# A change to a kernel

A Trainium2 kernel in raw Bass. Each change is traced through the code before it is run; then its result is given, and at the end why.

## The inputs

From the reference program:

~~~python
kernel_name = 'mk_early_fusion_d1_tok_img256_r4_c775e1'
~~~

The reference program's inputs, by name, type and shape:

~~~text
x: float32 [16, 1, 96, 96]
txt: float32 [16, 128, 64]
L0_tok_conv_w: float32 [4, 1, 2, 2]
L0_tok_conv_b: float32 [4]
L0_tok_wq: float32 [64, 64]
L0_tok_bq: float32 [64]
L0_tok_wk: float32 [64, 64]
L0_tok_bk: float32 [64]
L0_tok_wv: float32 [64, 64]
L0_tok_bv: float32 [64]
L0_tok_wo: float32 [64, 64]
L0_tok_bo: float32 [64]
L0_attn_base_phases: float32 [2048, 64]
L0_attn_Wk1: float32 [64, 64]
L0_attn_bk1: float32 [64]
L0_attn_Wk2: float32 [64, 32]
L0_attn_bk2: float32 [32]
L0_attn_Wq1: float32 [64, 64]
L0_attn_bq1: float32 [64]
L0_attn_Wq2: float32 [64, 32]
L0_attn_bq2: float32 [32]
L0_attn_Wvc: float32 [64, 64]
L0_attn_bvc: float32 [64]
L0_attn_Wvp: float32 [64, 64]
L0_attn_bvp: float32 [64]
L0_attn_Wg1: float32 [64, 16]
L0_attn_bg1: float32 [16]
L0_attn_Wg2: float32 [16, 2]
L0_attn_bg2: float32 [2]
L0_attn_ln_g: float32 [64]
L0_attn_ln_b: float32 [64]
L0_attn_Wo: float32 [64, 64]
L0_attn_bo: float32 [64]
L0_ffn_Wg: float32 [64, 8]
L0_ffn_bg: float32 [8]
L0_ffn_W1: float32 [8, 64, 256]
L0_ffn_b1: float32 [8, 256]
L0_ffn_W2: float32 [8, 256, 64]
L0_ffn_b2: float32 [8, 64]
~~~

## The kernel

This version passes the check below. Parts that the changes do not touch are left out, as marked.

~~~python
from contextlib import ExitStack
import numpy as np
import concourse.bass as bass
from concourse import mybir
F32 = mybir.dt.float32
F32R = mybir.dt.float32r
ACT = mybir.ActivationFunctionType
ALU = mybir.AluOpType
AX = mybir.AxisListType
B, IMG, D, TXT = 16, 96, 64, 128
CH = 4
PATCH = (IMG // 2) ** 2 // D
SI = CH * PATCH
SC = SI // 2
L = SI + TXT
NP = B // 2
COLS = NP * L
NWIN = COLS // 128
GW = [3, 4, 4, 4, 2]
NG = len(GW)
GC = [128 * sum(GW[:g]) for g in range(NG)]
assert sum(GW) == NWIN
E, HID = 8, 256
MCH = [(m, min(128, L - m)) for m in range(0, L, 128)]
MOFF = [0, L, 2 * L - 128]
MEND = MOFF[2] + L - 256
EPS = 1e-5
WARM_UP = 10
LAST_PAIR = [(GC[g] + 128 * GW[g] - 1) // L for g in range(NG)]
LAST_GROUP = [sum(c < L * (b + 1) for c in GC) - 1 for b in range(NP)]
TWO_PI_1 = 6.28125
TWO_PI_2 = float(np.float32(np.round((2 * np.pi - TWO_PI_1) * 2 ** 22) / 2 ** 22))
TWO_PI_3 = float(np.float32(2 * np.pi - TWO_PI_1 - TWO_PI_2))
ROUND = 1.5 * 2.0 ** 23
PI32 = 3.1415925
COL = {}
# ... lines 37 to 40 left out
NCOL = sum(n for _, n in COL.values())
ROW = {}
for _name, _n in [("bvc", 64), ("bo", 64), ("bg1", 16), ("wg2", 32), ("bg2", 2), ("bg", 8), ("rank", 8)]:
    ROW[_name] = (sum(n for _, n in ROW.values()), _n)
NROW = sum(n for _, n in ROW.values())
SPL = {}
for _name, _n in [("kq1", 128), ("vc", 64), ("vp", 256), ("g1", 16), ("gate", 8)]:
    SPL[_name] = (sum(n for _, n in SPL.values()), _n)
NSPL = sum(n for _, n in SPL.values())
MEM_BANK = [2 + 2 * (b % 2) for b in range(NP)]
VAL_BANK = [0] * NP
REC_BANK = [1] * NP
OUT_BANK = [4, 5]
PAIR_AT = {
    "qkv": (0, 0), "scores": (1, 1), "exps": (1, 4.7), "probs_n": (2, 0.5), "probs_t": (2, 4.5),
    "mix": (3, 3), "tok_out": (4, 4), "hidden": (9, 8), "phases": (10, 7.5), "phase_abs": (11, 0.4),
    "content": (11, 8.5), "values": (15, 8.6), "streams": (16, 0.6),
    "memory": (18, 8), "recall": (20, 7.5),
}
LN1_AT = {
    "h0_t": (5, 2.5), "ln1_stats": (6, 0.2), "ln1_norm": (6, 8.7), "xn_t": (7, 2.7),
    "residual": (7, 6.5), "mix_gate": (8, 6.784), "gate_z": (8, 6.785), "gate_t": (9, 7.6),
    "gate_p": (10, 12.2),
}
FIRST_AT = {
    "combine": (-7, 7.682), "ln2_stats": (-7, 8.2), "ln2_norm": (-6, 9), "norm_s": (-4, 0.7),
    "attn_out": (-4, 8.41), "ln3_stats": (-4, 8.6), "ln3_norm": (-2, 0.7), "xn2_t": (-1, 0.7),
    "route": (-1, 4.204), "route_t": (0, 10.2), "weights_t": (1, 8.5),
}
LATER_AT = {
    "combine": (-10, 10.6), "ln2_stats": (-10, 12), "ln2_norm": (-8, 0.05), "norm_s": (-7, 5.5),
    "attn_out": (-7, 10.2), "ln3_stats": (-7, 12), "ln3_norm": (-6, 11.4), "xn2_t": (-4, 10.2),
    "route": (-4, 10.998), "route_t": (-2, 0.3), "weights_t": (-2, 10.1),
}
EXPERT_AT = {
    "expert": (0, 10), "expert_out": (1, 10.5),
}
TRIG_AT = [
    (18, 1), (18, 1.1), (19, 19.372), (19, 20), (20, 20), (21, 20), (22, 20.53), (23, 20),
]
EXPERTS = 28
LN1_SHIFT = [0, 0, 0, 0, 0]
SHIFT = [0, 1, 1, 1, 1]
WARM = [
    (10, 9.5, 2), (12, 9.5, 2), (13, 9.5, 2), (14, 9.5, 2), (15, 9.5, 2), (17, 9.5, 2), (27, 0.5, 4),
    (28, 10.05, 6),
]
def make_plan():
    plan = [(slot, order, "keep_warm", n) for slot, order, n in WARM]
    plan.append((12, 0.6, "bias_t", 0))
    for b in range(NP):
        plan += [(slot + b, order, stage, b) for stage, (slot, order) in PAIR_AT.items()]
    plan += [(slot, order, "trig", b) for b, (slot, order) in enumerate(TRIG_AT)]
    for g in range(NG):
        plan += [(slot + LAST_PAIR[g] + LN1_SHIFT[g], order, stage, g) for stage, (slot, order) in LN1_AT.items()]
        start = EXPERTS + E * g
        steps = FIRST_AT if g == 0 else LATER_AT
        plan += [(slot + start + SHIFT[g], order, stage, g) for stage, (slot, order) in steps.items()]
        for e in range(E):
            plan += [(slot + start + e, order, stage, E * g + e) for stage, (slot, order) in EXPERT_AT.items()]
        plan.append((start + E + 1, 10.7, "finish", g))
    return [(stage, i) for _, _, stage, i in sorted(plan)]
PLAN = make_plan()
def fusion_block(nc, x_a, x_b, cols_d, tokw_d, phase_d, rows_d, attw_d, spl_d, txt_d, const_d, w1_d,
                 w2_d, b2_d, sel_d, out):
    with ExitStack() as ctx:
        def sb(name, shape, dt=F32):
            return ctx.enter_context(nc.sbuf_tensor(name, shape, dt))
        def sem(name):
            return ctx.enter_context(nc.semaphore(name))
# ... lines 111 to 114 left out
        ident = sb("ident", [128, 128])
        mask = sb("mask", [128, MEND])
# ... lines 117 to 125 left out
        phase = sb("phase", [128, 2, L])
        turns = sb("turns", [128, L])
        turn_p = sb("turn_p", [128, 2, L])
        turn_n = sb("turn_n", [128, 2, L])
# ... lines 130 to 134 left out
        featf = flat[:, 1152:2304].rearrange("p (b s) -> p b s", b=NP)
        early = sb("early", [128, 2 * NP * SI])
        qs = early[:, 0:NP * SI].rearrange("p (b s) -> p b s", b=NP)
        ks = early[:, NP * SI:2 * NP * SI].rearrange("p (b s) -> p b s", b=NP)
# ... lines 139 to 143 left out
        probs_t = early_p[:, 8 * SI:].rearrange("p (n h s) -> p n h s", n=2, h=2)
        mem = early_p[:, 0:4 * MEND].rearrange("p (n h s) -> p n h s", n=2, h=2)
# ... lines 146 to 154 left out
        xt = sb("xt", [128, COLS])
# ... lines 156 to 164 left out
        trig = sb("trig", [128, 2, COLS])
        vc = sb("vc", [128, NP, 384])
# ... lines 167 to 183 left out
        dl = sb("dl", [128, NG, 8])
        tl = sb("tl", [128, NG, 8])
        wsp = sb("wsp", [128, 4, 16])
        wt = sb("wt", [16, 2, 512])
        scaled = vs[:, :, :].rearrange("p (n a) c -> p n (a c)", n=2)
        acc = sb("acc", [128, 2, 512])
        b2_col = sb("b2_col", [128, E])
        wide = sb("wide", [128, 2, E, 512])
        rows_of = [nc.dram_tensor(f"rows_of{g}", [16, 128 * GW[g]], F32, kind="Internal").ap() for g in range(NG)]
        ps = ctx.enter_context(nc.psum_tensor("ps", [128, 8, 512], F32))
        ld = {n: sem("ld_" + n) for n in ("pixa", "pixb", "cols", "tokw", "phase", "rows", "attw", "spl",
                                          "txt", "ident", "mask", "w1", "w2", "b2", "diag")}
        S = {n: sem(n) for n in (
            "conv", "qk_mm", "v_mm", "qk_sb", "v_sb", "score_mm", "rowmax", "exps", "rowinv", "pnorm",
            "pt_mm", "pt_v", "pt_a", "mix_mm", "mix_sb", "tok_mm", "h0_sb",
            "ht_mm", "h0t", "xt_mm", "xt_sb", "mg_mm", "mg_z", "mg_t", "mg_p", "res_bo", "res_1",
            "zeros", "hid_mm", "hid_sb", "vp_mm", "vp_used", "vc_mm", "vc_sb", "ph_mm", "ph_sb",
            "ph_abs", "trig_sb", "cum_sb", "pos_sb", "reduced", "base_abs", "base_trig", "base_n", "consts",
# ... lines 202 to 211 left out
        def col(name, i=0, lo=0, hi=128):
            c = COL[name][0] + i
            return cols[lo:hi, c:c + 1]
        def row(name):
            a, n = ROW[name]
            return rows[:, a:a + n]
        def spl_cols(name):
            a, n = SPL[name]
            return spl_d[:, a:a + n]
        def diag(tile):
            return tile[:, :, :].rearrange("p h d -> p (h d)")
        def blocks(ap, width=64):
            return ap.rearrange("p (k d) -> p k d", d=width)
        def spread(ap, n, width=64):
            return ap.unsqueeze(2).to_broadcast([128, n, width])
        def over(ap, n):
            return ap.unsqueeze(1).to_broadcast([128, n, ap.shape[-1]])
        def nb(g):
            return 2 * GW[g]
        def cut(g):
            return slice(GC[g], GC[g] + 128 * GW[g])
        def added(g, e):
            return (E - 1) * g + e
        def xt_steps(g):
            return [range(w, min(w + 2, GW[g])) for w in range(0, GW[g], 2)]
        XT_DONE = [sum(len(xt_steps(k)) for k in range(g + 1)) for g in range(NG)]
        NXT = XT_DONE[-1]
        BLK_BEFORE = [sum(nb(k) for k in range(g)) for g in range(NG)]
        block = ctx.enter_context(nc.Block())
        @block.sync
        def _(sp):
# ... lines 243 to 248 left out
            for h in range(2):
                r = slice(64 * h, 64 * h + 64)
                sp.dma_start(vp_w[r, :], spl_cols("vp")[r, 128 * h:128 * h + 128]).then_inc(ld["diag"], 16)
                sp.dma_start(vc_w[r, h, :], spl_cols("vc")[r, :]).then_inc(ld["diag"], 16)
                sp.dma_start(g1_w[r, h, :], spl_cols("g1")[r, :]).then_inc(ld["diag"], 16)
                sp.dma_start(gate_w[r, h, :], spl_cols("gate")[r, :]).then_inc(ld["diag"], 16)
            sp.dma_start(attw[:, :], attw_d).then_inc(ld["attw"], 16)
            sp.dma_start(mask[:, :], const_d[:, 128:]).then_inc(ld["mask"], 16)
            sp.dma_start(w1[:, :], w1_d).then_inc(ld["w1"], 16)
            sp.dma_start(w2[:, :, :], w2_d).then_inc(ld["w2"], 16)
            sp.dma_start(b2[:, :], b2_d[0:16, :]).then_inc(ld["b2"], 16)
            def spread_weights(g):
                n = 128 * GW[g]
                sp.wait_ge(S["wt_sb"], g + 1)
                sp.dma_start(rows_of[g], wt[:, g % 2, 0:n]).then_inc(S["rows_out"], 16)
                if g >= 2:
                    sp.wait_ge(S["scaled_sb"], E * (g - 1))
                sp.wait_ge(S["rows_out"], 16 * (g + 1))
                for q in range(E // 2):
                    for h in range(2):
                        src = rows_of[g][8 * h + 2 * q:8 * h + 2 * q + 2, :].unsqueeze(0).to_broadcast([64, 2, n])
                        sp.dma_start(wide[64 * h:64 * h + 64, g % 2, 2 * q:2 * q + 2, 0:n], src)\
                            .then_inc(wide_ld[q], 16)
# ... lines 272 to 282 left out
        def _(pool):
            steps = [0]
            def link(ins):
                steps[0] += 1
                ins.then_inc(S["pchain"], 1)
                pool.wait_ge(S["pchain"], steps[0])
            link(pool.memset(ones[:, :], 1.0))
            pool.memset(ones[:, L:L + 1], 0.0).then_inc(S["consts"], 1)
            link(pool.memset(minus_half[:, :], -0.5))
            link(pool.memset(vc_w[:, :, :], 0.0))
            link(pool.memset(g1_w[:, :, :], 0.0))
            pool.memset(gate_w[:, :, :], 0.0).then_inc(S["zeros"], 1)
            pool.wait_ge(S["base_trig"], 1)
            pool.tensor_tensor(turn_n[:, :, :], turn_p[:, :, :], over(phase[:, 1, :], 2), ALU.mult)\
                .then_inc(S["base_n"], 1)
            pool.wait_ge(S["base_n"], 1)
            def root(kind, g):
                pool.wait_ge(var_ok[kind], g + 1)
                pool.tensor_tensor(rstd[:, kind, g % 2, 0:nb(g)], vare[:, kind, g % 2, 0:nb(g)],
                                   minus_half[:, 0:nb(g)], ALU.pow).then_inc(rstd_ok[kind], 1)
            for stage, i in PLAN:
                if stage == "ln1_stats":
                    root(0, i)
                elif stage == "residual":
                    pool.wait_ge(ld["rows"], 16)
                    pool.wait_ge(xn_ok[0], i + 1)
                    pool.tensor_tensor(blocks(res[:, cut(i)]), blocks(res[:, cut(i)]),
                                       over(row("bo"), nb(i)), ALU.add).then_inc(S["res_bo"], 1)
                    pool.wait_ge(S["res_bo"], i + 1)
                    pool.tensor_tensor(res[:, cut(i)], res[:, cut(i)], xn[:, i % 2, 0:128 * GW[i]],
                                       ALU.add).then_inc(S["res_1"], 1)
# ... lines 314 to 330 left out
        def _(act):
# ... lines 332 to 336 left out
            for v in range(2):
                act.wait_ge(ld["pixa" if v == 0 else "pixb"], 16)
                for c in range(CH):
                    act.activation(feat[:, 4 * v:4 * v + 4, c, :], pix[:, v, 0, :].rearrange("p (b s) -> p b s", b=4),
                                   ACT.Identity, scale=col("conv_w", 4 * c), bias=col("conv_b", c))\
                        .then_inc(S["tap0"], 1)
                if v == 0:
                    act.wait_ge(S["reduced"], 1)
                    act.activation(turn_p[:, 1, :], phase[:, 0, :], ACT.Sin)
                    act.activation(turns[:, :], phase[:, 0, :], ACT.Abs).then_inc(S["base_abs"], 1)
                    act.wait_ge(S["base_abs"], 1)
                    act.activation(turn_p[:, 0, :], turns[:, :], ACT.Sin, scale=-1.0, bias=col("half_pi"))\
                        .then_inc(S["base_trig"], 1)
            for stage, i in PLAN:
                if stage == "qkv":
                    act.wait_ge(S["v_mm"], i + 1)
                    if i >= 4:
                        act.wait_ge(S["mix_mm"], i - 3)
                    act.activation(vs[0:SC, i % 4, :], ps[0:SC, 1, 0:256], ACT.Copy).then_inc(S["v_sb"], 1)
                elif stage == "exps":
                    act.wait_ge(S["rowmax"], i + 1)
                    for k in range(4):
                        ins = act.activation(probs[0:SC, i % 2, k, :],
                                             ps[0:SC, 2 + 2 * (i % 2) + k // 2, SI * (k % 2):SI * (k % 2) + SI],
                                             ACT.Exp, bias=negmax[0:SC, i % 2, k:k + 1],
                                             accum_out=rsum[0:SC, i % 2, k:k + 1])
                    ins.then_inc(S["exps"], 1)
                elif stage == "probs_t":
                    act.wait_ge(S["pt_mm"], i + 1)
                    act.activation(probs_t[0:SC, i % 2, 1, :], ps[0:SC, 3 + 2 * (i % 2), 0:2 * SI], ACT.Copy)\
                        .then_inc(S["pt_a"], 1)
                elif stage == "mix":
                    act.wait_ge(S["mix_mm"], i + 1)
                    act.activation(mixed[:, i % 2, :], ps[:, 7, 0:SI], ACT.Identity, bias=col("bv"))\
                        .then_inc(S["mix_sb"], 1)
                elif stage == "tok_out":
                    act.wait_ge(S["tok_mm"], i + 1)
                    act.activation(h0s[:, i, 0:SI], ps[:, 6, 0:SI], ACT.Identity, bias=col("bo"))\
                        .then_inc(S["h0_sb"], 1)
# ... lines 376 to 425 left out
                elif stage == "weights_t":
                    act.wait_ge(S["wt_mm"], i + 1)
                    if i >= 2:
                        act.wait_ge(S["rows_out"], 16 * (i - 1))
                    act.activation(wt[:, i % 2, 0:128 * GW[i]], ps[0:16, 6, 0:128 * GW[i]], ACT.Copy)\
                        .then_inc(S["wt_sb"], 1)
                elif stage == "expert":
                    g = i // E
# ... lines 434 to 443 left out
        def _(dve):
            steps = [0]
            def link(ins):
                steps[0] += 1
                ins.then_inc(S["vchain"], 1)
                dve.wait_ge(S["vchain"], steps[0])
            dve.wait_ge(ld["phase"], 16)
            raw = phase[:, 0, :]
            link(dve.tensor_scalar(turns[:, :], raw, float(1 / (2 * np.pi)), ROUND, ALU.mult, ALU.add))
            link(dve.tensor_scalar(turns[:, :], turns[:, :], ROUND, None, ALU.subtract))
            for part in (TWO_PI_1, TWO_PI_2, TWO_PI_3):
                link(dve.scalar_tensor_tensor(out=raw, in0=turns[:, :], scalar=-part, in1=raw,
                                              op0=ALU.mult, op1=ALU.add))
            dve.tensor_scalar(raw, raw, PI32, -PI32, ALU.min, ALU.max).then_inc(S["reduced"], 1)
            dve.wait_ge(ld["cols"], 16)
            dve.wait_ge(ld["pixa"], 16)
            def conv_tap(v, tap):
                for c in range(CH):
                    if tap == 1:
                        dve.wait_ge(S["tap0"], 4 * v + c + 1)
                    else:
                        dve.wait_ge(S["conv"], 12 * v + 4 * (tap - 2) + c + 1)
                    o = feat[:, 4 * v:4 * v + 4, c, :]
                    dve.scalar_tensor_tensor(out=o, in0=pix[:, v, tap, :].rearrange("p (b s) -> p b s", b=4),
                                             scalar=col("conv_w", 4 * c + tap), in1=o, op0=ALU.mult, op1=ALU.add)\
                        .then_inc(S["conv"], 1)
            for tap in range(1, 4):
                conv_tap(0, tap)
            def mixer_weights():
                dve.wait_ge(ld["rows"], 16)
                wg2 = row("wg2").rearrange("p (a k) -> p a k", a=2)
                dve.tensor_tensor(gd[:, :], wg2[:, 0, :], wg2[:, 1, :], ALU.subtract)
                link(dve.tensor_tensor(gb[:, :], row("bg2")[:, 0:1], row("bg2")[:, 1:2], ALU.subtract))
# ... lines 477 to 494 left out
            def normalise(kind, g, dst):
                n = nb(g)
                dve.wait_ge(rstd_ok[kind], g + 1)
                dve.wait_ge(centred[kind], g + 1)
                return dve.tensor_tensor(blocks(dst[:, 0:64 * n]), blocks(dst[:, 0:64 * n]),
                                         spread(rstd[:, kind, g % 2, 0:n], n), ALU.mult)
            def pick(n, values, one_hot, best):
                link(dve.tensor_reduce(best, values, AX.X, ALU.max))
                link(dve.tensor_tensor(eq[:, 0:n, :], values, spread(best, n, 8), ALU.is_equal))
                link(dve.tensor_tensor(eq[:, 0:n, :], eq[:, 0:n, :], over(row("rank"), n), ALU.mult))
                link(dve.tensor_reduce(top[:, 3, 0:n], eq[:, 0:n, :], AX.X, ALU.max))
                link(dve.tensor_tensor(one_hot, eq[:, 0:n, :], spread(top[:, 3, 0:n], n, 8), ALU.is_equal))
            for stage, i in PLAN:
                if stage == "qkv":
                    dve.wait_ge(S["qk_mm"], i + 1)
                    dve.tensor_scalar(qs[:, i, :], ps[:, 0, 0:SI], col("bq"), float(D) ** -0.5, ALU.add, ALU.mult)
                    dve.tensor_scalar(ks[:, i, :], ps[:, 0, SI:2 * SI], col("bk"), None, ALU.add)\
                        .then_inc(S["qk_sb"], 1)
                    if i == 0:
                        mixer_weights()
                        dve.wait_ge(ld["pixb"], 16)
# ... lines 516 to 523 left out
                elif stage == "probs_n":
                    dve.wait_ge(S["exps"], i + 1)
                    dve.reciprocal(rinv[0:SC, i % 2, :], rsum[0:SC, i % 2, :]).then_inc(S["rowinv"], 1)
                    dve.wait_ge(S["rowinv"], i + 1)
                    dve.tensor_tensor(probs[0:SC, i % 2, :, :], probs[0:SC, i % 2, :, :],
                                      rinv[0:SC, i % 2, :].unsqueeze(2).to_broadcast([SC, 4, SI]), ALU.mult)\
                        .then_inc(S["pnorm"], 1)
                elif stage == "probs_t":
                    dve.wait_ge(S["pt_mm"], i + 1)
                    dve.tensor_copy(probs_t[0:SC, i % 2, 0, :], ps[0:SC, 2 + 2 * (i % 2), 0:2 * SI])\
                        .then_inc(S["pt_v"], 1)
                elif stage == "ln1_stats":
                    dve.wait_ge(S["h0t"], i + 1)
                    if i >= 2:
# ... lines 538 to 558 left out
                elif stage == "content":
                    dve.wait_ge(S["vc_mm"], i + 1)
                    if i == 0:
                        dve.wait_ge(ld["rows"], 16)
                    tail = MCH[2][1]
                    dve.tensor_tensor(blocks(vc[:, i, 0:256]), blocks(ps[:, 1, 0:256]), over(row("bvc"), 4), ALU.add)
                    dve.tensor_tensor(blocks(vc[0:tail, i, 256:384]), blocks(ps[0:tail, 1, 256:384]),
                                      row("bvc")[0:tail, :].unsqueeze(1).to_broadcast([tail, 2, 64]), ALU.add)\
                        .then_inc(S["vc_sb"], 1)
                elif stage == "streams":
                    dve.wait_ge(S["vp_mm"], i + 1)
                    if i == 0:
                        dve.wait_ge(S["base_trig"], 1)
                        dve.wait_ge(S["consts"], 1)
                        dve.wait_ge(S["score_mm"], NP)
# ... lines 574 to 587 left out
                elif stage == "memory":
                    dve.wait_ge(S["mem_mm"], i + 1)
                    if i == 0:
                        dve.wait_ge(ld["mask"], 16)
                        dve.wait_ge(S["mix_mm"], NP)
                    if i >= 2:
                        dve.wait_ge(S["rec_mm"], i - 1)
                    b0, full, tail = MEM_BANK[i], MOFF[2], MCH[2][1]
                    dve.tensor_tensor(mem[:, i % 2, :, 0:full], ps[:, b0:b0 + 2, 0:full],
                                      over(mask[:, 0:full], 2), ALU.mult)
                    dve.tensor_tensor(mem[0:tail, i % 2, :, full:MEND], ps[0:tail, b0:b0 + 2, full:MEND],
                                      mask[0:tail, full:MEND].unsqueeze(1).to_broadcast([tail, 2, tail]), ALU.mult)\
                        .then_inc(S["mem_sb"], 1)
                elif stage == "combine":
                    n = nb(i)
# ... lines 603 to 678 left out
        def _(pe):
            reader = {}
            def take(bank, read_out, count):
                if bank in reader:
                    pe.wait_ge(*reader[bank])
                reader[bank] = (S[read_out], count)
# ... lines 685 to 688 left out
            for stage, i in PLAN:
# ... lines 690 to 694 left out
                elif stage == "qkv":
                    if i == 0:
                        pe.wait_ge(ld["tokw"], 16)
                    pe.wait_ge(S["conv"], 12 if i < 4 else 24)
                    take(0, "qk_sb", i + 1)
                    pe.matmul(ps[:, 0, 0:SI], wq, featf[:, i, :], start=True, stop=True)
                    pe.matmul(ps[:, 0, SI:2 * SI], wk, featf[:, i, :], start=True, stop=True).then_inc(S["qk_mm"], 1)
                    take(1, "v_sb", i + 1)
                    for c in range(2):
                        ins = pe.matmul(ps[0:SC, 1, 128 * c:128 * c + 128], featf[:, i, SC * c:SC * c + SC], wv,
                                        start=True, stop=True)
                    ins.then_inc(S["v_mm"], 1)
                elif stage == "scores":
                    pe.wait_ge(S["qk_sb"], i + 1)
                    take(2 + 2 * (i % 2), "pt_v", i + 1)
                    take(3 + 2 * (i % 2), "pt_a", i + 1)
                    for c in range(2):
                        for h in range(2):
                            r = slice(64 * h, 64 * h + 64)
                            ins = pe.matmul(ps[0:SC, 2 + 2 * (i % 2) + h, SI * c:SI * c + SI],
                                            qs[r, i, SC * c:SC * c + SC], ks[r, i, :], start=True, stop=True)
                    ins.then_inc(S["score_mm"], 1)
                elif stage == "probs_t":
                    pe.wait_ge(S["pnorm"], i + 1)
                    if i == 0:
                        pe.wait_ge(ld["ident"], 16)
                    for h in range(2):
                        for c in range(2):
                            for t in range(2):
                                ins = pe.transpose(ps[0:SC, 2 + 2 * (i % 2) + h, SI * t + SC * c:SI * t + SC * c + SC],
                                                   probs[0:SC, i % 2, 2 * h + c, SC * t:SC * t + SC],
                                                   ident[0:SC, 0:SC])
                    ins.then_inc(S["pt_mm"], 1)
                elif stage == "mix":
                    pe.wait_ge(S["pt_v"], i + 1)
                    pe.wait_ge(S["pt_a"], i + 1)
                    pe.wait_ge(S["v_sb"], i + 1)
                    take(7, "mix_sb", i + 1)
                    for t in range(2):
# ... lines 734 to 791 left out
                elif stage == "content":
                    pe.wait_ge(S["xt_sb"], XT_DONE[LAST_GROUP[i]])
                    take(1, "vc_sb", i + 1)
                    for k, (m, size) in enumerate(MCH):
                        ins = pe.matmul(ps[0:size, 1, 128 * k:128 * k + 128], xt[:, L * i + m:L * i + m + size],
                                        diag(vc_w), start=True, stop=True)
                    ins.then_inc(S["vc_mm"], 1)
                elif stage == "phases":
# ... lines 800 to 810 left out
                elif stage == "memory":
                    pe.wait_ge(S["trig_sb"], i + 1)
                    take(MEM_BANK[i], "mem_sb", i + 1)
                    take(MEM_BANK[i] + 1, "mem_sb", i + 1)
                    for k, (m, size) in enumerate(MCH):
                        for h in range(2):
                            r = slice(64 * h, 64 * h + 64)
                            ins = pe.matmul(ps[0:size, MEM_BANK[i] + h, MOFF[k]:MOFF[k] + L - m],
                                            trig[r, 0, L * i + m:L * i + m + size], trig[r, 1, L * i + m:L * i + L],
                                            start=True, stop=True)
                    ins.then_inc(S["mem_mm"], 1)
                elif stage == "recall":
                    pe.wait_ge(S["mem_sb"], i + 1)
                    pe.wait_ge(S["vc_sb"], i + 1)
                    take(REC_BANK[i], "rec_sb", i + 1)
                    for k, (m, size) in enumerate(MCH):
                        for h in range(2):
                            o = 128 * k + 64 * h
                            ins = pe.matmul(ps[64 * h:64 * h + 64, REC_BANK[i], m:L], vc[0:size, i, o:o + 64],
                                            mem[0:size, i % 2, h, MOFF[k]:MOFF[k] + L - m],
                                            start=(k == 0), stop=(k == len(MCH) - 1))
                    ins.then_inc(S["rec_mm"], 1)
                elif stage == "combine":
                    pe.wait_ge(S["rec_sb"], LAST_PAIR[i] + 1)
                    pe.wait_ge(S["pos_sb"], LAST_PAIR[i] + 1)
                    take(6, "comb_sb", i + 1)
                    take(7, "comb_sb", i + 1)
# ... lines 838 to 864 left out
                elif stage == "weights_t":
                    pe.wait_ge(S["route_w"], i + 1)
                    take(6, "wt_sb", i + 1)
                    for w in range(GW[i]):
                        ins = pe.transpose(ps[0:16, 6, 128 * w:128 * w + 128], wsp[:, w, :], ident[:, :])
                    ins.then_inc(S["wt_mm"], 1)
                elif stage == "bias_t":
                    pe.wait_ge(ld["b2"], 16)
                    pe.wait_ge(ld["ident"], 16)
                    take(6, "b2_sb", 1)
                    pe.transpose(ps[:, 6, 0:16], b2[:, :], ident[0:16, 0:16]).then_inc(S["b2_mm"], 1)
                elif stage == "finish":
                    pe.wait_ge(S["acc_sb"], added(i, E - 1))
# ... lines 878 to 910 left out
def _stack(a):
    return np.concatenate([a, a], axis=0)
def _diagonal(a):
    out = np.zeros((128, 128), np.float32)
    out[0:64, 0:64] = a
    out[64:128, 64:128] = a
    return out
def kernel(**inputs):
# ... lines 919 to 928 left out
    col = {
        "conv_w": np.broadcast_to(tok["conv_w"].reshape(1, 16), (128, 16)),
        "conv_b": np.broadcast_to(tok["conv_b"].reshape(1, 4), (128, 4)),
        "bq": _stack(tok["bq"]), "bk": _stack(tok["bk"]), "bv": _stack(tok["bv"]), "bo": _stack(tok["bo"]),
        "kq1": np.concatenate([att["bk1"], att["bq1"]]),
        "k2": np.concatenate([att["bk2"]] * 4), "q2": np.concatenate([att["bq2"]] * 4),
# ... lines 935 to 939 left out
    row = {"bvc": att["bvc"], "bo": att["bo"], "bg1": att["bg1"], "wg2": att["Wg2"].T.reshape(-1),
           "bg2": att["bg2"], "bg": ffn["bg"], "rank": np.arange(8, 0, -1)}
# ... lines 942 to 945 left out
    mask = np.zeros((128, MEND), np.float32)
    for o, (m, size) in zip(MOFF, MCH):
# ... lines 948 to 956 left out
    phases = _stack(att["base_phases"][0:L].T)
# ... lines 958 to 977 left out
    args = [nc.dram_tensor(k, v.shape, F32, kind="ExternalInput").ap() for k, v in arrays.items()]
    out = nc.dram_tensor("out_0", (B * L, D), F32, kind="ExternalOutput").ap()
# ... lines 980 to 983 left out
~~~

## The check

Each version is built for the chip and then run in the instruction-level simulator with its race detector on. The run must end, and the outputs must be finite and agree with the reference within bounds. A version can fail by a data race, a semaphore race, a deadlock, NaN or inf, wrong values, a read of memory that it has not written, or a refusal by the build. The simulator fills memory that was never written with NaN and refuses most reads of bytes that still belong to an earlier tile.

## Change 1, to the kernel above

~~~diff
--- before.py
+++ after.py
@@ -22,8 +22,10 @@
 assert sum(GW) == NWIN
 E, HID = 8, 256
 MCH = [(m, min(128, L - m)) for m in range(0, L, 128)]
+CHUNK = [(0, 0), (128, 128), (L - 128, 256)]
 MOFF = [0, L, 2 * L - 128]
 MEND = MOFF[2] + L - 256
+TAIL = L - 256
 EPS = 1e-5
 WARM_UP = 10
 LAST_PAIR = [(GC[g] + 128 * GW[g] - 1) // L for g in range(NG)]
@@ -88,6 +90,7 @@
 def make_plan():
     plan = [(slot, order, "keep_warm", n) for slot, order, n in WARM]
     plan.append((12, 0.6, "bias_t", 0))
+    plan.append((8, 0.1, "base", 0))
     for b in range(NP):
         plan += [(slot + b, order, stage, b) for stage, (slot, order) in PAIR_AT.items()]
     plan += [(slot, order, "trig", b) for b, (slot, order) in enumerate(TRIG_AT)]
@@ -184,7 +187,7 @@
         dl = sb("dl", [128, NG, 8])
         tl = sb("tl", [128, NG, 8])
         wsp = sb("wsp", [128, 4, 16])
-        wt = sb("wt", [16, 2, 512])
+        wt = sb("wt", [64, 2, 128])
         scaled = vs[:, :, :].rearrange("p (n a) c -> p n (a c)", n=2)
         acc = sb("acc", [128, 2, 512])
         b2_col = sb("b2_col", [128, E])
@@ -194,8 +197,8 @@
         ld = {n: sem("ld_" + n) for n in ("pixa", "pixb", "cols", "tokw", "phase", "rows", "attw", "spl",
                                           "txt", "ident", "mask", "w1", "w2", "b2", "diag")}
         S = {n: sem(n) for n in (
-            "conv", "qk_mm", "v_mm", "qk_sb", "v_sb", "score_mm", "rowmax", "exps", "rowinv", "pnorm",
-            "pt_mm", "pt_v", "pt_a", "mix_mm", "mix_sb", "tok_mm", "h0_sb",
+            "conv", "q_mm", "k_mm", "v_mm", "q_sb", "k_sb", "v_sb", "score_mm", "rowmax", "exps", "rowinv", "pnorm",
+            "pt_mm", "pt_sb", "mix_mm", "mix_sb", "tok_mm", "h0_sb",
             "ht_mm", "h0t", "xt_mm", "xt_sb", "mg_mm", "mg_z", "mg_t", "mg_p", "res_bo", "res_1",
             "zeros", "hid_mm", "hid_sb", "vp_mm", "vp_used", "vc_mm", "vc_sb", "ph_mm", "ph_sb",
             "ph_abs", "trig_sb", "cum_sb", "pos_sb", "reduced", "base_abs", "base_trig", "base_n", "consts",
@@ -253,17 +256,23 @@
                 sp.dma_start(g1_w[r, h, :], spl_cols("g1")[r, :]).then_inc(ld["diag"], 16)
                 sp.dma_start(gate_w[r, h, :], spl_cols("gate")[r, :]).then_inc(ld["diag"], 16)
             sp.dma_start(attw[:, :], attw_d).then_inc(ld["attw"], 16)
-            sp.dma_start(mask[:, :], const_d[:, 128:]).then_inc(ld["mask"], 16)
+            sp.dma_start(mask[:, 0:MOFF[2]], const_d[:, 128:128 + MOFF[2]]).then_inc(ld["mask"], 16)
+            sp.dma_start(mask[128 - TAIL:128, MOFF[2]:MEND], const_d[0:TAIL, 128 + MOFF[2]:128 + MEND])\
+                .then_inc(ld["mask"], 16)
+            sp.dma_start(mask[0:128 - TAIL, MOFF[2]:MEND], const_d[TAIL:128, 128 + MOFF[2]:128 + MEND])\
+                .then_inc(ld["mask"], 16)
             sp.dma_start(w1[:, :], w1_d).then_inc(ld["w1"], 16)
             sp.dma_start(w2[:, :, :], w2_d).then_inc(ld["w2"], 16)
             sp.dma_start(b2[:, :], b2_d[0:16, :]).then_inc(ld["b2"], 16)
             def spread_weights(g):
                 n = 128 * GW[g]
                 sp.wait_ge(S["wt_sb"], g + 1)
-                sp.dma_start(rows_of[g], wt[:, g % 2, 0:n]).then_inc(S["rows_out"], 16)
+                for w in range(GW[g]):
+                    sp.dma_start(rows_of[g][:, 128 * w:128 * w + 128], wt[16 * w:16 * w + 16, g % 2, :])\
+                        .then_inc(S["rows_out"], 16)
                 if g >= 2:
                     sp.wait_ge(S["scaled_sb"], E * (g - 1))
-                sp.wait_ge(S["rows_out"], 16 * (g + 1))
+                sp.wait_ge(S["rows_out"], 16 * sum(GW[:g + 1]))
                 for q in range(E // 2):
                     for h in range(2):
                         src = rows_of[g][8 * h + 2 * q:8 * h + 2 * q + 2, :].unsqueeze(0).to_broadcast([64, 2, n])
@@ -291,11 +300,8 @@
             link(pool.memset(minus_half[:, :], -0.5))
             link(pool.memset(vc_w[:, :, :], 0.0))
             link(pool.memset(g1_w[:, :, :], 0.0))
+            link(pool.memset(wsp[:, :, :], 0.0))
             pool.memset(gate_w[:, :, :], 0.0).then_inc(S["zeros"], 1)
-            pool.wait_ge(S["base_trig"], 1)
-            pool.tensor_tensor(turn_n[:, :, :], turn_p[:, :, :], over(phase[:, 1, :], 2), ALU.mult)\
-                .then_inc(S["base_n"], 1)
-            pool.wait_ge(S["base_n"], 1)
             def root(kind, g):
                 pool.wait_ge(var_ok[kind], g + 1)
                 pool.tensor_tensor(rstd[:, kind, g % 2, 0:nb(g)], vare[:, kind, g % 2, 0:nb(g)],
@@ -303,6 +309,11 @@
             for stage, i in PLAN:
                 if stage == "ln1_stats":
                     root(0, i)
+                elif stage == "base":
+                    pool.wait_ge(S["base_trig"], 1)
+                    pool.tensor_tensor(turn_n[:, :, :], turn_p[:, :, :], over(phase[:, 1, :], 2), ALU.mult)\
+                        .then_inc(S["base_n"], 1)
+                    pool.wait_ge(S["base_n"], 1)
                 elif stage == "residual":
                     pool.wait_ge(ld["rows"], 16)
                     pool.wait_ge(xn_ok[0], i + 1)
@@ -340,15 +351,17 @@
                     act.activation(feat[:, 4 * v:4 * v + 4, c, :], pix[:, v, 0, :].rearrange("p (b s) -> p b s", b=4),
                                    ACT.Identity, scale=col("conv_w", 4 * c), bias=col("conv_b", c))\
                         .then_inc(S["tap0"], 1)
-                if v == 0:
+            for stage, i in PLAN:
+                if stage == "base":
                     act.wait_ge(S["reduced"], 1)
                     act.activation(turn_p[:, 1, :], phase[:, 0, :], ACT.Sin)
                     act.activation(turns[:, :], phase[:, 0, :], ACT.Abs).then_inc(S["base_abs"], 1)
                     act.wait_ge(S["base_abs"], 1)
                     act.activation(turn_p[:, 0, :], turns[:, :], ACT.Sin, scale=-1.0, bias=col("half_pi"))\
                         .then_inc(S["base_trig"], 1)
-            for stage, i in PLAN:
-                if stage == "qkv":
+                elif stage == "qkv":
+                    act.wait_ge(S["k_mm"], i + 1)
+                    act.activation(ks[:, i, :], ps[:, 1, 256:256 + SI], ACT.Identity, bias=col("bk")).then_inc(S["k_sb"], 1)
                     act.wait_ge(S["v_mm"], i + 1)
                     if i >= 4:
                         act.wait_ge(S["mix_mm"], i - 3)
@@ -363,8 +376,9 @@
                     ins.then_inc(S["exps"], 1)
                 elif stage == "probs_t":
                     act.wait_ge(S["pt_mm"], i + 1)
-                    act.activation(probs_t[0:SC, i % 2, 1, :], ps[0:SC, 3 + 2 * (i % 2), 0:2 * SI], ACT.Copy)\
-                        .then_inc(S["pt_a"], 1)
+                    b0 = 2 + 2 * (i % 2)
+                    act.activation(probs_t[0:SC, i % 2, :, :], ps[0:SC, b0:b0 + 2, 0:2 * SI], ACT.Copy)\
+                        .then_inc(S["pt_sb"], 1)
                 elif stage == "mix":
                     act.wait_ge(S["mix_mm"], i + 1)
                     act.activation(mixed[:, i % 2, :], ps[:, 7, 0:SI], ACT.Identity, bias=col("bv"))\
@@ -426,8 +440,8 @@
                 elif stage == "weights_t":
                     act.wait_ge(S["wt_mm"], i + 1)
                     if i >= 2:
-                        act.wait_ge(S["rows_out"], 16 * (i - 1))
-                    act.activation(wt[:, i % 2, 0:128 * GW[i]], ps[0:16, 6, 0:128 * GW[i]], ACT.Copy)\
+                        act.wait_ge(S["rows_out"], 16 * sum(GW[:i - 1]))
+                    act.activation(wt[:, i % 2, :], ps[0:64, 6, 0:128], ACT.Copy)\
                         .then_inc(S["wt_sb"], 1)
                 elif stage == "expert":
                     g = i // E
@@ -447,14 +461,6 @@
                 steps[0] += 1
                 ins.then_inc(S["vchain"], 1)
                 dve.wait_ge(S["vchain"], steps[0])
-            dve.wait_ge(ld["phase"], 16)
-            raw = phase[:, 0, :]
-            link(dve.tensor_scalar(turns[:, :], raw, float(1 / (2 * np.pi)), ROUND, ALU.mult, ALU.add))
-            link(dve.tensor_scalar(turns[:, :], turns[:, :], ROUND, None, ALU.subtract))
-            for part in (TWO_PI_1, TWO_PI_2, TWO_PI_3):
-                link(dve.scalar_tensor_tensor(out=raw, in0=turns[:, :], scalar=-part, in1=raw,
-                                              op0=ALU.mult, op1=ALU.add))
-            dve.tensor_scalar(raw, raw, PI32, -PI32, ALU.min, ALU.max).then_inc(S["reduced"], 1)
             dve.wait_ge(ld["cols"], 16)
             dve.wait_ge(ld["pixa"], 16)
             def conv_tap(v, tap):
@@ -505,11 +511,19 @@
                 link(dve.tensor_reduce(top[:, 3, 0:n], eq[:, 0:n, :], AX.X, ALU.max))
                 link(dve.tensor_tensor(one_hot, eq[:, 0:n, :], spread(top[:, 3, 0:n], n, 8), ALU.is_equal))
             for stage, i in PLAN:
-                if stage == "qkv":
-                    dve.wait_ge(S["qk_mm"], i + 1)
-                    dve.tensor_scalar(qs[:, i, :], ps[:, 0, 0:SI], col("bq"), float(D) ** -0.5, ALU.add, ALU.mult)
-                    dve.tensor_scalar(ks[:, i, :], ps[:, 0, SI:2 * SI], col("bk"), None, ALU.add)\
-                        .then_inc(S["qk_sb"], 1)
+                if stage == "base":
+                    dve.wait_ge(ld["phase"], 16)
+                    raw = phase[:, 0, :]
+                    link(dve.tensor_scalar(turns[:, :], raw, float(1 / (2 * np.pi)), ROUND, ALU.mult, ALU.add))
+                    link(dve.tensor_scalar(turns[:, :], turns[:, :], ROUND, None, ALU.subtract))
+                    for part in (TWO_PI_1, TWO_PI_2, TWO_PI_3):
+                        link(dve.scalar_tensor_tensor(out=raw, in0=turns[:, :], scalar=-part, in1=raw,
+                                                      op0=ALU.mult, op1=ALU.add))
+                    dve.tensor_scalar(raw, raw, PI32, -PI32, ALU.min, ALU.max).then_inc(S["reduced"], 1)
+                elif stage == "qkv":
+                    dve.wait_ge(S["q_mm"], i + 1)
+                    dve.tensor_scalar(qs[:, i, :], ps[:, 0, 0:SI], col("bq"), float(D) ** -0.5, ALU.add, ALU.mult)\
+                        .then_inc(S["q_sb"], 1)
                     if i == 0:
                         mixer_weights()
                         dve.wait_ge(ld["pixb"], 16)
@@ -528,10 +542,6 @@
                     dve.tensor_tensor(probs[0:SC, i % 2, :, :], probs[0:SC, i % 2, :, :],
                                       rinv[0:SC, i % 2, :].unsqueeze(2).to_broadcast([SC, 4, SI]), ALU.mult)\
                         .then_inc(S["pnorm"], 1)
-                elif stage == "probs_t":
-                    dve.wait_ge(S["pt_mm"], i + 1)
-                    dve.tensor_copy(probs_t[0:SC, i % 2, 0, :], ps[0:SC, 2 + 2 * (i % 2), 0:2 * SI])\
-                        .then_inc(S["pt_v"], 1)
                 elif stage == "ln1_stats":
                     dve.wait_ge(S["h0t"], i + 1)
                     if i >= 2:
@@ -560,10 +570,7 @@
                     dve.wait_ge(S["vc_mm"], i + 1)
                     if i == 0:
                         dve.wait_ge(ld["rows"], 16)
-                    tail = MCH[2][1]
-                    dve.tensor_tensor(blocks(vc[:, i, 0:256]), blocks(ps[:, 1, 0:256]), over(row("bvc"), 4), ALU.add)
-                    dve.tensor_tensor(blocks(vc[0:tail, i, 256:384]), blocks(ps[0:tail, 1, 256:384]),
-                                      row("bvc")[0:tail, :].unsqueeze(1).to_broadcast([tail, 2, 64]), ALU.add)\
+                    dve.tensor_tensor(blocks(vc[:, i, :]), blocks(ps[:, 1, 0:384]), over(row("bvc"), 6), ALU.add)\
                         .then_inc(S["vc_sb"], 1)
                 elif stage == "streams":
                     dve.wait_ge(S["vp_mm"], i + 1)
@@ -588,15 +595,12 @@
                 elif stage == "memory":
                     dve.wait_ge(S["mem_mm"], i + 1)
                     if i == 0:
-                        dve.wait_ge(ld["mask"], 16)
+                        dve.wait_ge(ld["mask"], 48)
                         dve.wait_ge(S["mix_mm"], NP)
                     if i >= 2:
                         dve.wait_ge(S["rec_mm"], i - 1)
-                    b0, full, tail = MEM_BANK[i], MOFF[2], MCH[2][1]
-                    dve.tensor_tensor(mem[:, i % 2, :, 0:full], ps[:, b0:b0 + 2, 0:full],
-                                      over(mask[:, 0:full], 2), ALU.mult)
-                    dve.tensor_tensor(mem[0:tail, i % 2, :, full:MEND], ps[0:tail, b0:b0 + 2, full:MEND],
-                                      mask[0:tail, full:MEND].unsqueeze(1).to_broadcast([tail, 2, tail]), ALU.mult)\
+                    b0 = MEM_BANK[i]
+                    dve.tensor_tensor(mem[:, i % 2, :, :], ps[:, b0:b0 + 2, 0:MEND], over(mask[:, :], 2), ALU.mult)\
                         .then_inc(S["mem_sb"], 1)
                 elif stage == "combine":
                     n = nb(i)
@@ -696,18 +700,19 @@
                     if i == 0:
                         pe.wait_ge(ld["tokw"], 16)
                     pe.wait_ge(S["conv"], 12 if i < 4 else 24)
-                    take(0, "qk_sb", i + 1)
-                    pe.matmul(ps[:, 0, 0:SI], wq, featf[:, i, :], start=True, stop=True)
-                    pe.matmul(ps[:, 0, SI:2 * SI], wk, featf[:, i, :], start=True, stop=True).then_inc(S["qk_mm"], 1)
+                    take(0, "q_sb", i + 1)
+                    pe.matmul(ps[:, 0, 0:SI], wq, featf[:, i, :], start=True, stop=True).then_inc(S["q_mm"], 1)
                     take(1, "v_sb", i + 1)
+                    pe.matmul(ps[:, 1, 256:256 + SI], wk, featf[:, i, :], start=True, stop=True).then_inc(S["k_mm"], 1)
                     for c in range(2):
                         ins = pe.matmul(ps[0:SC, 1, 128 * c:128 * c + 128], featf[:, i, SC * c:SC * c + SC], wv,
                                         start=True, stop=True)
                     ins.then_inc(S["v_mm"], 1)
                 elif stage == "scores":
-                    pe.wait_ge(S["qk_sb"], i + 1)
-                    take(2 + 2 * (i % 2), "pt_v", i + 1)
-                    take(3 + 2 * (i % 2), "pt_a", i + 1)
+                    pe.wait_ge(S["q_sb"], i + 1)
+                    pe.wait_ge(S["k_sb"], i + 1)
+                    take(2 + 2 * (i % 2), "pt_sb", i + 1)
+                    take(3 + 2 * (i % 2), "pt_sb", i + 1)
                     for c in range(2):
                         for h in range(2):
                             r = slice(64 * h, 64 * h + 64)
@@ -726,8 +731,7 @@
                                                    ident[0:SC, 0:SC])
                     ins.then_inc(S["pt_mm"], 1)
                 elif stage == "mix":
-                    pe.wait_ge(S["pt_v"], i + 1)
-                    pe.wait_ge(S["pt_a"], i + 1)
+                    pe.wait_ge(S["pt_sb"], i + 1)
                     pe.wait_ge(S["v_sb"], i + 1)
                     take(7, "mix_sb", i + 1)
                     for t in range(2):
@@ -792,8 +796,8 @@
                 elif stage == "content":
                     pe.wait_ge(S["xt_sb"], XT_DONE[LAST_GROUP[i]])
                     take(1, "vc_sb", i + 1)
-                    for k, (m, size) in enumerate(MCH):
-                        ins = pe.matmul(ps[0:size, 1, 128 * k:128 * k + 128], xt[:, L * i + m:L * i + m + size],
+                    for k, (m, _) in enumerate(CHUNK):
+                        ins = pe.matmul(ps[:, 1, 128 * k:128 * k + 128], xt[:, L * i + m:L * i + m + 128],
                                         diag(vc_w), start=True, stop=True)
                     ins.then_inc(S["vc_mm"], 1)
                 elif stage == "phases":
@@ -812,22 +816,22 @@
                     pe.wait_ge(S["trig_sb"], i + 1)
                     take(MEM_BANK[i], "mem_sb", i + 1)
                     take(MEM_BANK[i] + 1, "mem_sb", i + 1)
-                    for k, (m, size) in enumerate(MCH):
+                    for k, (m, q) in enumerate(CHUNK):
                         for h in range(2):
                             r = slice(64 * h, 64 * h + 64)
-                            ins = pe.matmul(ps[0:size, MEM_BANK[i] + h, MOFF[k]:MOFF[k] + L - m],
-                                            trig[r, 0, L * i + m:L * i + m + size], trig[r, 1, L * i + m:L * i + L],
+                            ins = pe.matmul(ps[:, MEM_BANK[i] + h, MOFF[k]:MOFF[k] + L - q],
+                                            trig[r, 0, L * i + m:L * i + m + 128], trig[r, 1, L * i + q:L * i + L],
                                             start=True, stop=True)
                     ins.then_inc(S["mem_mm"], 1)
                 elif stage == "recall":
                     pe.wait_ge(S["mem_sb"], i + 1)
                     pe.wait_ge(S["vc_sb"], i + 1)
                     take(REC_BANK[i], "rec_sb", i + 1)
-                    for k, (m, size) in enumerate(MCH):
+                    for k, (_, q) in enumerate(CHUNK):
                         for h in range(2):
                             o = 128 * k + 64 * h
-                            ins = pe.matmul(ps[64 * h:64 * h + 64, REC_BANK[i], m:L], vc[0:size, i, o:o + 64],
-                                            mem[0:size, i % 2, h, MOFF[k]:MOFF[k] + L - m],
+                            ins = pe.matmul(ps[64 * h:64 * h + 64, REC_BANK[i], q:L], vc[:, i, o:o + 64],
+                                            mem[:, i % 2, h, MOFF[k]:MOFF[k] + L - q],
                                             start=(k == 0), stop=(k == len(MCH) - 1))
                     ins.then_inc(S["rec_mm"], 1)
                 elif stage == "combine":
@@ -865,9 +869,8 @@
                 elif stage == "weights_t":
                     pe.wait_ge(S["route_w"], i + 1)
                     take(6, "wt_sb", i + 1)
-                    for w in range(GW[i]):
-                        ins = pe.transpose(ps[0:16, 6, 128 * w:128 * w + 128], wsp[:, w, :], ident[:, :])
-                    ins.then_inc(S["wt_mm"], 1)
+                    pe.transpose(ps[0:64, 6, 0:128], wsp[:, :, :].rearrange("p w k -> p (w k)"), ident[:, :])\
+                        .then_inc(S["wt_mm"], 1)
                 elif stage == "bias_t":
                     pe.wait_ge(ld["b2"], 16)
                     pe.wait_ge(ld["ident"], 16)
~~~

### Trace

1. Hunks in order.
 - CHUNK = [(0,0),(128,128),(144,256)] and TAIL = 16 are added. A plan entry "base" is added at (8, 0.1).
 - wt becomes [64, 2, 128].
 - qk_mm, qk_sb, pt_v and pt_a become q_mm, k_mm, q_sb, k_sb and pt_sb.
 - The mask load becomes three DMAs. The rows_of store becomes one DMA per window, with new rows_out thresholds.
 - Pool adds a memset of wsp and moves turn_n into "base". ACT moves its Sin work there and takes over the K evacuation, now from bank 1 columns 256:400.
 - ACT evacuates both probs_t banks. DVE moves the range reduction and drops K and probs_t.
 - The vc and mem evacuations each become one full-height op. The PE stages qkv, scores, mix, content, memory, recall and weights_t follow suit.

2. Constants. PATCH is 36, SI 144, SC 72, L 272, NP 8. MOFF is [0, 272, 416] and MEND is 432. GW is [3, 4, 4, 4, 2].

3. Mask and last chunk. In chunk 2 partition p of vc holds token 144 + p, so tokens 256..271 sit on partitions 112..127. The memory matmul writes `ps[:, bank, 416:432]` from trig[.,0] columns 144..271 and trig[.,1] columns 256..271. Does the mask match? `mask[128 - TAIL:128, MOFF[2]:MEND]` takes const rows 0..15, the old tail triangle, and mask rows 0..111 take const rows 16..127. The host starts from `np.zeros((128, MEND))`; the fill lines are left out, but its loop goes over (m, size), and size is 16 for the tail. Rows 0..111 then multiply to zero, so tokens 144..255 are not counted twice. Recall writes columns 256:272 with 128 contracted rows of written vc and mem. The three DMAs give 48, and DVE waits for 48. The column bounds 384 and 432 stay below 512.

4. weights_t. `wsp` viewed as [128, 64] transposes into ps[0:64, 6, 0:128], and row 16w + k is window w, row k. SP copies `wt[16 * w:16 * w + 16, g % 2, :]` to columns 128w, the old layout. For g = 0 only three windows are filled, and the fourth is read too: the new memset zeroes it. For g = 4 windows 2 and 3 hold older weights, finite and never stored. Could the memset hit a later DVE write? The zeros increment follows it, and the diagonal weight matrices need those zeros first; the lines that wait on it are left out, and the routing comes far downstream of those matrices.

5. rows_out. After g = 0 the count is 48, after g = 1 it is 112, after g = 4 it is 272. ACT at i = 2 waits for 16*3 = 48. Can increments of group 1 fill that count early? SP waits for 48 within group 0 before it issues the stores of group 1, so 48 means group 0 is complete. For i = 4 the threshold is 16*11 = 176, and SP waited for it likewise before group 3. It closes.

6. base. DVE, ACT, Pool and PE walk the same sorted PLAN. DVE sends reduced, ACT waits for it, computes and sends base_trig, and Pool waits for that. Nothing that DVE needs before slot 8 depends on base_trig; the printed reader in "streams" stands at (16, 0.6). `turns` is rewritten by ACT only after reduced, whose DVE chain is linked. No cycle shows.

7. probs_t. ACT reads banks b0 and b0+1 after pt_mm. PE's next use of either bank is guarded by `take(..., "pt_sb", i + 1)`, and mix waits for pt_sb. Partitions 0:72 and 288 columns fit each bank. The WAR on probs_t[i % 2] has the shape of the old ACT half: for pair 2 ACT's pt_mm follows PE's scores and transposes, which come after mix of pair 0 in plan order ((3,3) against (4,4.5)). It closes.

8. qkv on PE. The new order for pair i is:
 `pe.matmul(ps[:, 0, 0:SI], wq, ...)` with q_mm;
 `take(1, "v_sb", i + 1)`;
 `pe.matmul(ps[:, 1, 256:256 + SI], wk, ...)` with k_mm;
 two V matmuls into `ps[0:SC, 1, 0:128]` and `ps[0:SC, 1, 128:256]`, the second with v_mm.
 Columns: V covers 0:256, K covers 256:400, disjoint. The V matmuls use start=True; by the Trainium skill's page on PSUM this clears has_written bits over the bank and not data, so K's values survive.

9. Who reads K, and when? ACT: `act.wait_ge(S["k_mm"], i + 1)`, then `act.activation(ks[:, i, :], ps[:, 1, 256:256 + SI], ...)`, and only after that `act.wait_ge(S["v_mm"], i + 1)`. For i = 0, k_mm reaches 1 when the K matmul completes. ACT may start to read bank 1 on partitions 0..127. PE has no wait between the K matmul and the V matmuls, so two V matmuls write bank 1 on partitions 0..71, quadrants 0, 1 and 2, in the same span.

10. Is there anything that orders the read against these writes? k_mm orders only the K matmul before the read. v_mm is waited for after the read is issued. take(1, ...) for i = 0 has no earlier reader, and for later pairs it waits for the previous reader of the bank, ahead of the K matmul. The k_sb wait stands in "scores", after the V matmuls. So the pair is unordered for i = 0, for a middle pair such as 3, and for 7.

11. Do disjoint columns excuse it? The PSUM page of the Trainium skill states that a TensorE write and a ScalarE read on one bank and quadrant collide, also at disjoint columns, and asks for guards by bank. In the version before the change Q and K shared bank 0 with one increment after both matmuls, and V had bank 1 alone, read after v_mm; that arrangement had no such overlap.

12. The rest. The next writer of bank 1 takes v_sb, which ACT issues after the K read on its in-order queue. DVE reads Q from bank 0 while PE writes bank 1, different banks. Operand starts at partitions 0 and 64 are unchanged for compute engines; start 112 occurs only in a DMA. wt shrinks and no other SBUF buffer grows.

13. Weighing. Layout, counts and the moved stage hold where printed. The K read of bank 1 beside the V matmuls is unordered in every pair and is met first at pair 0, long before any output. Its values may well stay right in simulation, so the expected failure is a reported PSUM bank conflict and not wrong numbers.

Verdict before the run: it fails with a data race (chance of passing: 8 in 100).

### Result

The version failed with a data race.

~~~text
PsumBankConflict: PSUM bank conflict (core 0): Activation READ(ps) and the earlier PE WRITE(ps) both use PSUM bank 1, partitions 0-31, and nothing orders them: the earlier instruction is PE instruction #14 and engine Activation is only synchronized with PE instructions through #12.
Prior Instruction I-1963 :  PE Matmult out=[dt.float32@ps_set+640:[[4096, 72], [1, 128]]] in=[dt.float32@tokw_set+384:[[512, 128], [1, 128]], dt.float32@arena_set+1224:[[4096, 128], [1, 72]]] start_tensor_calc=True stop_tensor_calc=True tile_size=(128, 128) tile_position=(0, 0)  update:S[v_mm]++1
Current Instruction I-381 : ACT Activation wait:S[k_mm]>=1 out=[dt.float32@early_set+1152:[[2304, 128], [1, 144]]] in=[dt.float32@ps_set+768:[[4096, 128], [1, 144]], dt.float32@cols_set+21:[[50, 128], [1, 1]], 1, 0] func=ActivationFunctionType.Identity  update:S[k_sb]++1
~~~

## Trying a fix

Steps 9 and 10 found this: I-1963, offset 640, is the second V matmul of bank 1, PE #14; I-381 reads K at 768 after `S[k_mm]>=1`, covering only #12. The read needs v_mm; waiting earlier on ACT keeps PE unstalled and the K move intact.

~~~diff
--- before.py
+++ after.py
@@ -362,6 +362,6 @@
                 elif stage == "qkv":
                     act.wait_ge(S["k_mm"], i + 1)
+                    act.wait_ge(S["v_mm"], i + 1)
                     act.activation(ks[:, i, :], ps[:, 1, 256:256 + SI], ACT.Identity, bias=col("bk")).then_inc(S["k_sb"], 1)
-                    act.wait_ge(S["v_mm"], i + 1)
                     if i >= 4:
                         act.wait_ge(S["mix_mm"], i - 3)
~~~

The second V matmul, the last PE write of bank 1 in this stage, now precedes the K read, and the next writer waits for v_sb from a later ACT instruction. No deadlock arises: PE issues the V matmuls without needing k_sb. No count or buffer changes. The remaining risk is a fault hidden behind this early one, in the wsp memset, the moved base stage or the last chunk, whose left-out readers cannot be checked. Chance of passing: 85 in 100.

The patched version passed the check.

The run confirms that reading K after `v_mm` removes the conflict and that no second fault was hidden in the simulated check; the version was not run on a chip. The patch cures the fault and keeps K in bank 1. It gives up the overlap of the K read with the V matmuls. The `k_mm` wait left in front of the new one is redundant, because `v_mm` already covers the K matmul.

## Why change 1 failed

The deciding rule comes from the check's bank guard and from the PSUM page of the Trainium skill: accesses by two engines must be ordered wherever they share a bank and quadrant, whatever their addresses. On a chip, overlapping accesses can raise error 1004 and mostly return wrong data to the reader, at disjoint columns too (this kernel on a chip: not run).

The trace in hindsight. The verdict before the run was right, by the right cause; steps 9 to 11 decided it. Step 7 is false in "PE's scores and transposes, which come after mix of pair 0": scores of pair 2 sits at (3, 1), before mix of pair 0 at (3, 3). Only the transposes, at (4, 4.5), come after, and they suffice for the reuse of `probs_t`. Steps 3 and 4 rested on left-out lines, for the mask fill and for the wait on `zeros`. The patched version keeps the mask, `wt`, `rows_out`, `base` and `probs_t` code of the change untouched and passes, which bears those stages out in the simulated check.

To carry over. When a result moves into a PSUM bank that later matmuls of the same stage also write, check that the read on another engine is ordered against each of those matmuls that shares a quadrant with it, even if the columns are disjoint. Either the reader waits for the last of them, as here, or those matmuls wait for the read.
